# A change to a kernel

A Trainium2 kernel in raw Bass. Each change is traced through the code before it is run; then its result is given, and at the end why.

## The inputs

From the reference program:

~~~python
kernel_name = 'mk_adaln_d1_jaxref_r4_51b11c'
_drawn_inputs = setup_inputs
def setup_inputs(seed: int=0):
    np.random.seed(seed)
    _w = jnp.asarray
    def _L0_attn_setup():
        import jax, jax.numpy as jnp
        import numpy as np
        EMBED_DIM = 256
        NUM_HEADS = 16
        HEAD_DIM = EMBED_DIM // NUM_HEADS
        key = jax.random.key(seed)
        k1, k2, k3, k4 = jax.random.split(key, 4)
        B, S, D = (2, 512, EMBED_DIM)
        x = jax.random.normal(k1, (B, S, D), dtype=jnp.float32)
        xpos = jax.random.randint(k2, (B, S), 0, 512, dtype=jnp.int32)
        qkv_w = jax.random.normal(k3, (3 * D, D), dtype=jnp.float32) * D ** (-0.5)
        proj_w = jax.random.normal(k4, (D, D), dtype=jnp.float32) * D ** (-0.5)
        proj_b = jnp.zeros((D,), dtype=jnp.float32)
        return {'x': x, 'xpos': xpos, 'qkv_w': qkv_w, 'proj_w': proj_w, 'proj_b': proj_b}
    _L0_attn_in = _L0_attn_setup()
    def _L0_ffn_setup():
        import jax, jax.numpy as jnp
        import numpy as np
        B, T, D, H, R, N = (16, 256, 256, 64, 64, 8)
        key = jax.random.key(seed)
        ks = jax.random.split(key, 8)
        s = lambda k, shape, fan: jax.random.normal(k, shape, jnp.float32) / np.sqrt(fan)
        return {'x': jax.random.normal(ks[0], (B, T, D), jnp.float32), 'W_base': s(ks[1], (D, D), D), 'b_base': jnp.zeros((D,), jnp.float32), 'W_enc': s(ks[2], (N, D, H), D), 'b_enc': jnp.zeros((N, H), jnp.float32), 'W_dec': s(ks[3], (N, H, D), H), 'b_dec': jnp.zeros((N, D), jnp.float32), 'W_down': s(ks[4], (N, D, R), D), 'b_down': jnp.zeros((N, R), jnp.float32), 'W_up': s(ks[5], (N, R, D), R), 'b_up': jnp.zeros((N, D), jnp.float32), 'connected_idx': jnp.arange(N, dtype=jnp.int32)}
    _L0_ffn_in = _L0_ffn_setup()
    _L0_c = _w((lambda *s: np.random.randn(*s).astype(np.float32) * 0.05)(4, 256))
    _L0_wmod = _w((lambda *s: np.random.randn(*s).astype(np.float32) * 0.05)(256, 6 * 256) * 256 ** (-0.5))
    _d = {'L0_attn_x': _L0_attn_in['x'], 'L0_attn_xpos': _L0_attn_in['xpos'], 'L0_attn_qkv_w': _L0_attn_in['qkv_w'], 'L0_attn_proj_w': _L0_attn_in['proj_w'], 'L0_attn_proj_b': _L0_attn_in['proj_b'], 'L0_ffn_W_base': _L0_ffn_in['W_base'], 'L0_ffn_b_base': _L0_ffn_in['b_base'], 'L0_ffn_W_enc': _L0_ffn_in['W_enc'], 'L0_ffn_b_enc': _L0_ffn_in['b_enc'], 'L0_ffn_W_dec': _L0_ffn_in['W_dec'], 'L0_ffn_b_dec': _L0_ffn_in['b_dec'], 'L0_ffn_W_down': _L0_ffn_in['W_down'], 'L0_ffn_b_down': _L0_ffn_in['b_down'], 'L0_ffn_W_up': _L0_ffn_in['W_up'], 'L0_ffn_b_up': _L0_ffn_in['b_up'], 'L0_ffn_connected_idx': _L0_ffn_in['connected_idx'], 'L0_c': _L0_c, 'L0_wmod': _L0_wmod}
    _x0 = _d['L0_attn_x']
    _d['L0_attn_x'] = jax.random.normal(jax.random.fold_in(jax.random.key(seed), 1), (4, 1024, 256), dtype=_x0.dtype)
    del _x0
    return _d
def setup_inputs(seed=0):
    import zlib
    import numpy as np
    out = dict(_drawn_inputs(seed))
    spreads = {'L0_attn_proj_b': (0.0, 0.565),
     'L0_ffn_b_base': (0.0, 0.316),
     'L0_ffn_b_enc': (0.0, 0.1),
     'L0_ffn_b_dec': (0.0, 0.1),
     'L0_ffn_b_down': (0.0, 0.472),
     'L0_ffn_b_up': (0.0, 0.343)}
    factors = {'L0_attn_qkv_w': 2.818, 'L0_attn_proj_w': 2.766}
    for name, (base, spread) in spreads.items():
        noise = np.random.default_rng([zlib.crc32(name.encode()), seed]).standard_normal(out[name].shape)
        drawn = base * np.exp(spread * noise) if base else spread * noise
        out[name] = jnp.asarray(drawn.astype(out[name].dtype))
    for name, factor in factors.items():
        out[name] = (out[name] * factor).astype(out[name].dtype)
    return out
~~~

## The kernel

This version passes the check below. Parts that the changes do not touch are left out, as marked.

~~~python
from collections import Counter, deque
from contextlib import ExitStack
import concourse.bass as bass
from concourse import mybir
F = mybir.dt.float32
R = mybir.dt.float32r
I32 = mybir.dt.int32
U32 = mybir.dt.uint32
ACT = mybir.ActivationFunctionType
ALU = mybir.AluOpType
AX = mybir.AxisListType
NB, T, D = 4, 1024, 256
NH, HD = 16, 16
NE, H = 8, 64
QC = 48
QM = QC + 2
UB = 64
NU = UB * NB
NM = 32 * 8 * NB
EPS = 1e-5
PIECES = {"qk": 2, "v": 2, "proj": 2, "enc": 2, "gram": 6, "half": 3, "base": 2, "mid": 2,
          "out": 2, "ln2n": 2}
BANKED = {"modmm", "modT", "ln1turn", "qk", "v", "mturn", "oturn", "atturn", "proj", "xturn", "enc", "gram",
          "half", "base", "select", "mid", "out", "setupa", "setupb", "setupq", "setupc"}
SHORT = {"ln1turn", "mturn", "oturn", "atturn", "xturn", "select"}
QUIET = {"ln1load", "ln1s", "ln1n", "prep", "bn2", "ln2s", "ln2n", "xsq", "pick", "fetch"}
BURSTS = (3, 3, 2)
PLACE = (0, 1, 2, 0, 1, 2, 0, 1)
SHARE = 1.45
LEAD = 56
MB, EB, XB, SB = (0, 1, 2), (3, 4, 5), (6,), (5, 2)
SEQ = [(gi, c) for gi in range(4 * NB - 4) for c in range(2)]
SEQ += [(4 * NB - 4 + g, c) for g, c in ((0, 0), (1, 0), (0, 1), (2, 0), (3, 0), (1, 1), (2, 1), (3, 1))]
LAST = NB - 1
def plan():
    due = {}
    def at(u, *steps):
        due.setdefault(u, []).extend(steps)
    at(0, ("gates",))
    at(5, ("qk", 0, 1, 1, 0), ("qk", 0, 1, 1, 1))
    for b in range(NB + 1):
        B = UB * b
        if b >= 1:
            q = b - 1
            halves = ((B - 31, (0, 1)), (B, (2, 3))) if q == LAST else ((B + 3, (0, 1, 2, 3)),)
            for u, ks in halves:
                for th in sorted({k // 2 for k in ks}):
                    if q == LAST or th == 1:
                        at(u - 1, ("atturn", q, th), ("atturn", q, 2 + th))
                for k in ks:
                    at(u, ("proj", q, k), ("bn2", q, k), ("ln2s", q, k), ("ln2n", q, k), ("xsq", q, k))
                    at(u, ("xturn", q, k))
                for t in range(2 * ks[0], 2 * ks[-1] + 2):
                    at(u + 1, ("enc", q, t))
                for p in range(4):
                    at(u + 2, ("half", q, p, ks[0] // 2) if q == LAST else ("gram", q, p))
            at(B + 6, ("pick", q), ("select", q), ("fetch", q))
            if q == LAST:
                for k in range(4):
                    at(B + 6 if k > 1 else B - 10, ("base", q, k))
            for h in range(2):
                at(B + 7, ("mid", q, h), ("out", q, 2 * h), ("out", q, 2 * h + 1))
        if b < NB:
            if b:
                at(B + 0, ("qk", b, 1, 0, 0), ("qk", b, 1, 0, 1))
                at(B + (4 if b == LAST else 6), ("qk", b, 1, 1, 0), ("qk", b, 1, 1, 1))
            if b < LAST:
                at(B + 55, ("atturn", b, 0), ("atturn", b, 2))
            at(B + (36 if b == LAST else 60), ("prep", b))
        if b + 1 < NB:
            for k in range(4):
                at(B + 11, ("ln1load", b + 1, k), ("ln1s", b + 1, k), ("ln1n", b + 1, k), ("ln1turn", b + 1, k))
            at(B + 33, ("qk", b + 1, 0, 0, 0), ("qk", b + 1, 0, 0, 1))
            at(B + 38, ("qk", b + 1, 0, 1, 0), ("qk", b + 1, 0, 1, 1))
            at(B + 44 if b else B + 18, *(("v", b + 1, k) for k in range(4)))
    return due
def before(s):
    if len(s) == 1:
        return []
    kind, b, a = s[0], s[1], s[2:]
    if kind == "ln1load":
        return [(("ln1turn", b, a[0] - 1), 0)] if a[0] else []
    if kind == "ln1s":
        return [(("ln1load", b, a[0]), 1)]
    if kind == "ln1n":
        return [(("ln1s", b, a[0]), 1)]
    if kind == "ln1turn":
        return [(("ln1n", b, a[0]), 1)] + ([(("qk", b - 1, 1, 1, 1), 0)] if b else [])
    if kind == "qk":
        return [(("ln1turn", b, 2 * a[2] + i), 1) for i in range(2)]
    if kind == "v":
        return [(("ln1turn", b, a[0]), 1)]
    if kind == "atturn":
        return [(("oturn", turned(b, a[0])), 1)] + ([(("gram", b - 1, 3), 0)] if b else [])
    if kind == "prep":
        return [(("out", b - 1, 3), 1)] if b else []
    if kind == "proj":
        return [(("atturn", b, a[0] // 2 + i), 0) for i in (0, 2)] + [(("prep", b), 4)]
    if kind == "bn2":
        return [(("proj", b, a[0]), 0)]
    if kind == "ln2s":
        return [(("bn2", b, a[0]), 0)]
    if kind == "ln2n":
        return [(("ln2s", b, a[0]), 1)]
    if kind == "xsq":
        return [(("ln2n", b, a[0]), 1)]
    if kind == "xturn":
        return [(("ln2n", b, 2 * (a[0] // 2) + i), 1) for i in range(2)]
    if kind == "enc":
        return [(("xturn", b, 2 * (a[0] // 4) + i), 1) for i in range(2)]
    if kind == "gram":
        return [(("enc", b, t), 1) for t in range(8)]
    if kind == "half":
        return [(("enc", b, 4 * a[1] + t), 1) for t in range(4)]
    if kind == "base":
        return [(("xturn", b, 2 * (a[0] // 2) + i), 1) for i in range(2)]
    if kind == "pick":
        return [(("half", b, 3, 1) if b == LAST else ("gram", b, 3), 0)] + [(("xsq", b, k), 0) for k in range(4)]
    if kind == "select":
        return [(("pick", b), 1)]
    if kind == "fetch":
        return [(("select", b), 0)]
    if kind == "mid":
        return [(("fetch", b), 2)]
    if kind == "out":
        return [(("mid", b, a[0] // 2), 0)] + ([(("base", b, a[0]), 0)] if b == LAST else [])
    return []
def turned(b, k):
    return max(SEQ.index((4 * b + 2 * (k // 2) + i, k % 2)) for i in range(2))
def copies(n, w):
    return [("copy", n, w, g, i) for g in (0, 1) for i in range(12 if (n, w, g) == (0, 0, 0) else 6)]
def order():
    out = [("open",), ("ln1s", 0, 0), ("modmm", 0), ("ln1s", 0, 1), ("modT",)]
    out += [("ln1n", 0, 0), ("ln1turn", 0, 0), ("ln1s", 0, 2), ("ln1n", 0, 1), ("ln1turn", 0, 1)]
    out += [("ln1s", 0, 3), ("ln1n", 0, 2), ("ln1turn", 0, 2), ("ln1n", 0, 3), ("ln1turn", 0, 3)]
    for w in (1, 0):
        for half in range(2):
            out += [(("qk", 0, 0, w, half), p) for p in range(2)]
    q, k = copies(0, 0), copies(0, 1)
    out += k[:6] + q[:12] + k[6:] + q[12:]
    out += [(("v", 0, t), p) for t in range(4) for p in range(2)] + [("modmm", 1), ("modmm", 2)]
    beside = deque([[("setupa",)], [(("qk", 0, 1, 0, 0), p) for p in range(2)], [("setupb",)],
                    [(("qk", 0, 1, 0, 1), p) for p in range(2)], [("setupq",)], [("setupc",)]])
    for i in range(LEAD):
        out.append(("M", i))
        if i % 5 == 4 and beside:
            out += beside.popleft()
        if i == 31:
            out.append(("mmax", 0))
        if i == 37:
            out.append(("mturn", 0))
    due, m = plan(), LEAD
    moving, waiting, begun = deque(copies(1, 0)), {"short": [], "long": [], "quiet": []}, []
    done = {("ln1turn", 0, k): -9 for k in range(4)}
    def come(u):
        for s in due.get(u, ()):
            queue = waiting["short" if s[0] in SHORT else "quiet" if s[0] in QUIET else "long"]
            queue.insert(sum(w[0] == "qk" for w in queue) if s[0] == "qk" else len(queue), s)
    def next_of(queue, u):
        if queue == "long" and begun:
            return begun.pop()
        for s in waiting[queue]:
            if all(done.get(p, u + 1) + lag <= u for p, lag in before(s)):
                waiting[queue].remove(s)
                return (s, 0) if s[0] in PIECES else s
        return None
    def put(s, u):
        out.append(s)
        step, p = s if isinstance(s[0], tuple) else (s, 0)
        if p + 1 < PIECES.get(step[0], 1):
            if step[0] in QUIET:
                put((step, p + 1), u)
            else:
                begun.append((step, p + 1))
            return
        done[step] = u
        if step[0] == "qk" and step[4] == 1:
            moving.extend(copies(2 * step[1] + step[2], step[3]))
    def maximum():
        nonlocal m
        if m < NM:
            out.append(("M", m))
            m += 1
            if m % 32 == 0:
                out.append(("mmax", m // 32 - 1))
                waiting["short"].insert(0, ("mturn", m // 32 - 1))
    def long(u, credit):
        while credit >= 1:
            s = next_of("long", u)
            if s is None:
                break
            put(s, u)
            credit -= 1
            if not begun and m < NM:
                break
        return credit
    credit = 0.0
    for u0 in range(0, NU, 2):
        if u0 % 8 == 0 and u0:
            waiting["short"].append(("oturn", u0 // 8 - 1))
        come(u0)
        come(u0 + 1)
        tiles = deque((u0 + i // 4, i % 4) for i in range(8))
        for n, pairs in enumerate(BURSTS):
            u = u0 + 2 * n / 3
            if n == 2:
                short = [s for s in (next_of("short", u) for _ in range(2)) if s]
            for _ in range(pairs):
                out.append(("E", *tiles.popleft()))
                maximum()
            for _ in range(3 if u0 >= UB * LAST else 2):
                if moving:
                    out.append(moving.popleft())
            s = next_of("quiet", u)
            if s:
                put(s, u)
            if n == 0:
                if u0:
                    out += [("PV", u0 - 2), ("PV", u0 - 1)]
            else:
                if n == 2:
                    for s in short:
                        put(s, u)
                credit = long(u, min(credit + (SHARE if u0 < UB * LAST else 2), 2.5))
            s = next_of("quiet", u)
            if s:
                put(s, u)
    out += [("PV", NU - 2), ("PV", NU - 1)]
    waiting["short"].append(("oturn", NU // 8 - 1))
    u = NU
    while u < NU + 10 or any(waiting.values()) or begun:
        come(u)
        s = next_of("short", u)
        while s:
            put(s, u)
            s = next_of("short", u)
        for _ in range(2):
            s = next_of("long", u)
            if s:
                put(s, u)
        s = next_of("quiet", u)
        while s:
            put(s, u)
            s = next_of("quiet", u)
        u += 1
    return out
class Steps:
    def __init__(self):
        self.list, self.nth, self.turn = order(), {}, {}
        kinds, uses, at = Counter(), Counter(), {}
        begun, unfinished = False, None
        for n, s in enumerate(self.list):
            s, piece = s if isinstance(s[0], tuple) else (s, 0)
            if s == unfinished and piece == PIECES[s[0]] - 1:
                unfinished = None
            if s in self.nth:
                continue
            kinds[s[0]] += 1
            self.nth[s] = kinds[s[0]]
            begun = begun or s[0] == "M"
            if s[0] == "E":
                bank = EB[PLACE[4 * (s[1] % 2) + s[2]]]
            elif s[0] == "M":
                bank = s[1] % 5 if s[1] < LEAD else MB[PLACE[(s[1] - LEAD) % 8]]
            elif s[0] in BANKED:
                late = kinds["PV"] == NU
                taken = self.turn[unfinished][0] if unfinished else None
                free = range(7)
                if begun and not late:
                    free = (5, 6) if not kinds["E"] else SB if s[0] in SHORT else XB if kinds["M"] < NM else XB + MB[:2]
                bank = min((i for i in free if i != taken), key=lambda x: at.get(x, -1))
                if s[0] in PIECES:
                    unfinished = s
            else:
                continue
            at[bank] = n
            self.turn[s] = (bank, uses[bank])
            uses[bank] += 1
class Link:
    def __init__(self, sem):
        self.sem, self.n = sem, 0
    def up(self):
        self.n += 1
        return self.sem, 1
    def now(self):
        return self.sem, self.n
class Waits:
    def __init__(self, e):
        self.e, self.seen = e, {}
    def wait_ge(self, sem, n):
        if n > self.seen.get(id(sem), 0):
            self.seen[id(sem)] = n
            self.e.wait_ge(sem, n)
def adaln_block(nc, x, wqkvT, wpT, pb, wbase, bbase, wenc, benc, bencc, wdec, wdecT, bdecT,
                wdown, bdown, wup, bup, cidx, cT, wmod, consts, out):
    ctx = ExitStack()
    with ctx:
        def sb(name, shape, dt=F):
            return ctx.enter_context(nc.sbuf_tensor(name, shape, dt))
        def sem(name):
            return ctx.enter_context(nc.semaphore(name))
        pM = ctx.enter_context(nc.psum_tensor("pM", [128, 3, 512], F))
        pE = ctx.enter_context(nc.psum_tensor("pE", [128, 3, 512], F))
        pO = ctx.enter_context(nc.psum_tensor("pO", [128, 512], F))
        pX = ctx.enter_context(nc.psum_tensor("pX", [128, 512], F))
        modd = nc.dram_tensor("modd", [NB, 6 * D], F, kind="Internal").ap()
        QO = sb("QO", [128, 2, 4, T], R)
        KO = sb("KO", [128, 2, 4, T], R)
        V = sb("V", [128, 2, 8, NH, HD + 1])
        P = sb("P", [128, 3, 4, 512])
        hi = sb("hi", [128, T], R)
        lo = sb("lo", [128, T], R)
        osb = sb("osb", [128, 512])
        Atok = sb("Atok", [128, 8, D])
        xin = sb("xin", [128, 2, D])
        h1T = sb("h1T", [128, 2, T])
        h2T = sb("h2T", [128, 2, T])
        x2 = sb("x2", [128, 8, D])
        X = sb("X", [128, 8, D + 2])
        Hb = sb("Hb", [128, 8, 512])
        mid = sb("mid", [128, 512])
        wqkv_s = sb("wqkv_s", [128, 2, 3 * D])
        wp_s = sb("wp_s", [128, 2, D])
        wpg = sb("wpg", [128, 2, D])
        wb_s = sb("wb_s", [128, 2, D])
        wbg = sb("wbg", [128, 2, D])
        wenc_s = sb("wenc_s", [128, 2, 512])
        wd = sb("wd", [128, 4, D + 2])
        ww = sb("ww", [128, 4, 128])
        wdn = sb("wdn", [128, 2, H])
        bdn = sb("bdn", [H, 1])
        wug = sb("wug", [H + 1, D])
        bbr = sb("bbr", [H + 1, D])
        bc = sb("bc", [128, 4, D])
        pbb = sb("pbb", [128, D])
        nbe = sb("nbe", [128, 512])
        cst = sb("cst", [128, 138])
        cT_s = sb("cT_s", [128, 2, NB])
        sg = sb("sg", [128, 3, 2 * NB])
        modT = sb("modT", [128, 4, NB])
        ones = sb("ones", [128, 8])
        st1 = sb("st1", [128, 4, 2, 6])
        mv1 = sb("mv1", [128, 4, 2, 2])
        rs1 = sb("rs1", [128, 4, 2, 2])
        st2 = sb("st2", [128, 8, 6])
        mv2 = sb("mv2", [128, 8, 2])
        rs2 = sb("rs2", [128, 2, 8])
        nh = sb("nh", [128, 8])
        mx = sb("mx", [128, 2, 16, 2])
        mxc = sb("mxc", [128, 16])
        mhl = sb("mhl", [128, 2, 32])
        mh = sb("mh", [128, 16], R)
        mT = sb("mT", [32, 2, 128])
        rec = sb("rec", [128, 4, 4])
        junk = sb("junk", [128, 258])
        junk2 = sb("junk2", [128, 256])
        accC = sb("accC", [128, 2, 4])
        accA = sb("accA", [128, 2, 4])
        ps = sb("ps", [128, 4])
        pl8 = sb("pl8", [128, 4, 2])
        xsq = sb("xsq", [128, 8])
        xsq1 = sb("xsq1", [128, 1])
        xbar = sb("xbar", [128, 2, 2])
        bT = sb("bT", [128, 2, 8])
        bTm = sb("bTm", [128, 2, 8])
        bTq = sb("bTq", [128, 2, 8])
        be = sb("be", [128, 4, 8])
        bec = sb("bec", [128, 4])
        bdT = sb("bdT", [128, 2, 8])
        trow = sb("trow", [1, 8])
        connf = sb("connf", [1, 8])
        conni = sb("conni", [1, 8], I32)
        sel = sb("sel", [1, 8, 8])
        selu = sb("selu", [1, 8], U32)
        seli = sb("seli", [1, 1], I32)
        ident = cst[:, 0:128]
        bmask = cst[:, 128:130]
        iota8 = cst[0:1, 130:138]
        wmod_s = Hb[:, 0:6, :].rearrange("p a b -> p (a b)").rearrange("p (c n) -> p c n", c=2)
        wdT_s = Hb[:, 6:8, :]
        AT = Hb[:, 0:4, :].rearrange("p a b -> p (a b)").rearrange("p (c n) -> p c n", c=2)
        gt = Atok[0:NB, 0:4, :].rearrange("p (a b) n -> p a b n", a=2)
        modr = X[0:NB, :, :].rearrange("p a b -> p (a b)")
        c8 = cT_s[:, :, :].rearrange("p a b -> p (a b)")
        pf = P[0:2, 0:2, :, :].rearrange("p a b n -> p (a b n)")
        x_tiles = x.rearrange("b (t p) d -> b p t d", p=128)
        out_tiles = out.rearrange("b (t p) d -> b p t d", p=128)
        wmod_c = wmod.rearrange("(c p) n -> p c n", p=128)
        S = Steps()
        nth, turn = S.nth, S.turn
        s_full = [sem(f"full{i}") for i in range(7)]
        s_free = [sem(f"free{i}") for i in range(7)]
        s_pv = sem("pv")
        s_sgexp, s_hi, s_osb, s_xsq, s_alink = (sem(n) for n in ("sgexp", "hi", "osb", "xsq", "alink"))
        s_sg, s_ca, s_modT, s_gates, s_zero = (sem(n) for n in ("sg", "ca", "modT", "gates", "zero"))
        s_mv1, s_xn0, s_mxc, s_mv2, s_X = (sem(n) for n in ("mv1", "xn0", "mxc", "mv2", "X"))
        s_be, s_bT, s_nbe, s_pl, s_pick, s_idx, s_vlink = (
            sem(n) for n in ("be", "bT", "nbe", "pl", "pick", "idx", "vlink"))
        s_fill, s_rs1, s_xn, s_mhl, s_rs2 = (sem(n) for n in ("fill", "rs1", "xn", "mhl", "rs2"))
        s_wpg, s_x2, s_xone, s_wug, s_plink = (sem(n) for n in ("wpg", "x2", "xone", "wug", "plink"))
        d_cst, d_cT, d_wmod0, d_wmod1, d_wqkv, d_kone, d_modd = (
            sem("d_" + n) for n in ("cst", "cT", "wmod0", "wmod1", "wqkv", "kone", "modd"))
        d_xin0 = [sem(f"d_xin{k}") for k in range(4)]
        d_xin, d_bc, d_x2, d_sel, d_out = (sem("d_" + n) for n in ("xin", "bc", "x2", "sel", "out"))
        d_w = [sem(f"d_w{i}") for i in range(11)]
        d_op = [[[sem(f"d_op{w}{slot}{g}") for g in range(2)] for slot in range(2)] for w in range(2)]
        d_q0 = [sem(f"d_q0{c}") for c in range(2)]
        d_op0 = [sem(f"d_opp{g}") for g in range(2)]
        d_m = [[sem(f"d_m{i}{j}") for j in range(4)] for i in range(2)]
        def bank(s):
            i = turn[s][0]
            return pM[:, i, :] if i < 3 else pE[:, i - 3, :] if i < 6 else pX[:, :]
        def vacant(s):
            i, n = turn[s]
            return s_free[i], n
        def full(*s):
            i, n = turn[s]
            return s_full[i], n + 1
        def emptied(*s):
            i, n = turn[s]
            return s_free[i], n + 1
        def fills(s):
            return s_full[turn[s][0]], 1
        def empties(s):
            return s_free[turn[s][0]], 1
        def landed(n, w, g, c=1):
            if (n, w, g) == (0, 0, 0):
                return d_q0[c], 16 * 6
            if n == 0 and w == 1:
                return d_op0[g], 16 * 6
            uses = n // 2 + 1 - (n % 2 == 0 and (w == 1 or g == 0))
            return d_op[w][n % 2][g], 16 * 6 * uses
        def rows_of(b):
            return h1T if b == LAST else AT
        def operand(buf, gi, j, rows, sl):
            base = 64 * (j % 2)
            return buf[base:base + rows, (gi // 2) % 2, 2 * (gi % 2) + j // 2, sl]
        def maximum(i):
            hq, k = divmod(i, 32)
            jp, r = divmod(k, 16)
            return hq, 2 * jp + 1 - r % 2, r // 4, r // 2 % 2
        def move(w, slot, g, i, src, sl=slice(0, T)):
            par, r = divmod(i, 3)
            row, p0 = 32 * (2 * g + par), 64 * par + 16 * r
            dst = (KO if w else QO)[p0:p0 + 16, slot, 2 * g:2 * g + 2, sl]
            return dst.bitcast(F), src[r][row:row + 32, sl].bitcast(F)
        def tokens(b, k):
            return xin[:, :, :] if b else x2[:, 2 * k:2 * k + 2, :]
        def halves(o, w, b):
            if (b, o, w) == (0, 0, 1):
                return h2T[:, 0, :].bitcast(R), h2T[:, 1, :].bitcast(R)
            return hi, lo
        def step(s):
            return s if isinstance(s[0], tuple) else (s, 0)
        def tensor(e):
            pe = Waits(e)
            def mm(o, lhsT, rhs, start=True, stop=True):
                return e.matmul(o, lhsT, rhs, start=start, stop=stop)
            for s in S.list:
                s, piece = step(s)
                kind = s[0]
                if s in turn and piece == 0:
                    pe.wait_ge(*vacant(s))
                    o = bank(s)
# ... lines 465 to 475 left out
                elif kind == "M":
# ... lines 477 to 482 left out
                    mm(o, operand(QO, gi, j, QC, slice(q0, q0 + 128)),
                       operand(KO, gi, j, QC, slice(512 * kh, 512 * kh + 512))).then_inc(*fills(s))
                elif kind == "PV":
                    u = s[1]
                    gi, kb, b = SEQ[u // 8][0], u % 8, u // UB
# ... lines 488 to 520 left out
                elif kind == "ln1turn":
# ... lines 522 to 527 left out
                    a.then_inc(*fills(s))
                elif kind == "qk":
                    b, oc, w, half = s[1:]
                    r0 = 256 * w + 128 * oc
# ... lines 532 to 627 left out
                elif kind == "select":
                    b = s[1]
                    L = o[0:1, 0:8]
# ... lines 631 to 637 left out
                    mm(L, xsq1[:, 0:1], ones[:, :], False, False)
                    pe.wait_ge(*emptied("setupq"))
                    mm(L, ones[0:1, 0:1], trow[:, :], False, True).then_inc(*fills(s))
                elif kind == "mid":
# ... lines 642 to 648 left out
                elif kind == "out":
# ... lines 650 to 660 left out
                    if t == 1:
                        a.then_inc(*fills(s))
                elif kind == "setupa":
                    pe.wait_ge(s_be, 1)
                    pe.wait_ge(d_w[0], 16)
# ... lines 666 to 669 left out
                    a.then_inc(*fills(s))
                elif kind == "setupb":
                    pe.wait_ge(s_bT, 1)
                    pe.wait_ge(d_w[1], 16)
# ... lines 674 to 677 left out
                    a.then_inc(*fills(s))
                elif kind == "setupq":
                    pe.wait_ge(s_bT, 3)
                    for c in range(2):
                        a = mm(o[0:1, 0:8], ones[:, 0:1], bTq[:, c, :], c == 0, c == 1)
                    a.then_inc(*fills(s))
                elif kind == "setupc":
                    for p in range(4):
                        for c in range(2):
# ... lines 687 to 689 left out
        def scalar(e):
# ... lines 691 to 693 left out
            for s in S.list:
                s, piece = step(s)
                kind = s[0]
                last = piece == PIECES.get(kind, 1) - 1
                if kind == "E":
                    u, j = s[1:]
# ... lines 700 to 704 left out
                    e.activation(P[:, u % 3, j, :], bank(s), ACT.Exp).then_inc(*empties(s))
                elif kind == "PV" and s[1] % 8 == 7:
                    hq = s[1] // 8
                    if hq:
# ... lines 709 to 725 left out
                elif kind == "ln1turn":
                    b, k = s[1:]
                    if b:
                        act.wait_ge(*full("qk", b - 1, 1, 1, 1))
                    act.wait_ge(s_modT, 1)
                    act.wait_ge(*full(*s))
# ... lines 732 to 734 left out
                    a.then_inc(*empties(s))
                elif kind == "qk" and last:
                    b, oc, w, half = s[1:]
                    n = 2 * b + oc
                    if (n, w) != (0, 0) and (n, w) != (0, 1):
                        m, v = (n, 0) if w else (n - 1, 1)
                        m, v = (0, 0) if (m, v) == (0, 1) else (m, v)
# ... lines 742 to 746 left out
                    e.activation(halves(oc, w, b)[0][:, cs], bank(s), ACT.Copy,
                                 scale=1.0 if w else 0.25).then_inc(s_hi, 1)
                elif kind == "v" and last:
                    b, k = s[1:]
                    if b >= 2:
# ... lines 752 to 757 left out
                elif kind == "atturn":
                    b, k = s[1:]
                    c, th = k // 2, k % 2
                    if b < LAST:
                        act.wait_ge(*(full("gram", b - 1, 3) if b else full("setupc")))
                    else:
                        act.wait_ge(*full("qk", b, 1, 1, 1))
                        act.wait_ge(*full("v", b, 3))
                    act.wait_ge(*full(*s))
# ... lines 767 to 777 left out
                elif kind == "xturn":
# ... lines 779 to 787 left out
                    e.activation(h2T[:, c, 512 * th:512 * th + 512], bank(s), ACT.Identity,
                                 accum_out=xbar[:, c, th:th + 1]).then_inc(*empties(s))
                elif kind == "mid" and last:
                    b, h = s[1:]
                    if (b, h) != (0, 0):
# ... lines 793 to 797 left out
        def vector(e):
# ... lines 799 to 802 left out
            for s in S.list:
                s, piece = step(s)
                kind = s[0]
                last = piece == PIECES.get(kind, 1) - 1
                if kind == "M":
                    hq, j, qb, kh = maximum(s[1])
# ... lines 809 to 814 left out
                elif kind == "mmax":
# ... lines 816 to 818 left out
                    if hq:
                        dve.wait_ge(s_mhl, hq)
                    e.tensor_tensor(mxc[:, :], v[:, :, 0], v[:, :, 1], ALU.min).then_inc(s_mxc, 1)
                elif kind == "oturn":
                    hq = s[1]
# ... lines 824 to 846 left out
                elif kind == "modT":
# ... lines 848 to 851 left out
                    e.engine_nop().then_inc(s_modT, 1)
                elif kind == "modmm" and s[1] == 0:
                    dve.wait_ge(*emptied(*s))
                    e.tensor_scalar(modr[:, 256:512], modr[:, 256:512], 1.0, None, ALU.add).then_inc(s_ca, 1)
                elif kind == "gates":
                    dve.wait_ge(*emptied("modmm", 1))
                    dve.wait_ge(*emptied("modmm", 2))
# ... lines 859 to 870 left out
                elif kind == "ln1s":
# ... lines 872 to 883 left out
                    a.then_inc(s_mv1, 1)
                elif kind == "ln1n" and s[1] == 0:
                    k = s[2]
                    xt = tokens(0, k)
# ... lines 888 to 891 left out
                    a.then_inc(s_xn0, 1)
                elif kind == "qk" and last:
                    b, oc, w, half = s[1:]
                    hi_, lo_ = halves(oc, w, b)
                    cs = slice(512 * half, 512 * half + 512)
                    dve.wait_ge(s_hi, nth[s])
                    e.scalar_tensor_tensor(out=lo_[:, cs], in0=bank(s), scalar=1.0 if w else 0.25,
                                           in1=hi_[:, cs].bitcast(F), op0=ALU.mult,
                                           op1=ALU.subtract).then_inc(*empties(s))
                elif kind == "proj" and last:
                    b, k = s[1:]
                    sl = x2[:, 2 * k:2 * k + 2, :]
# ... lines 904 to 912 left out
                elif kind == "ln2s":
# ... lines 914 to 917 left out
                    a.then_inc(s_mv2, 1)
                elif kind == "ln2n" and piece < 2:
                    b, k = s[1:]
                    dve.wait_ge(s_rs2, nth["ln2s", b, k])
# ... lines 922 to 932 left out
                    else:
# ... lines 934 to 938 left out
                        a.then_inc(s_X, 1)
                elif kind == "enc" and last:
                    b, t = s[1:]
                    dve.wait_ge(s_nbe, 1)
# ... lines 943 to 947 left out
                    e.tensor_tensor(Hb[:, t, :], bank(s), nbe[:, :], ALU.max).then_inc(*empties(s))
                elif kind in ("gram", "half") and last:
                    b, p, th = s[1:] if kind == "half" else (*s[1:], 0)
                    dve.wait_ge(*full(*s))
# ... lines 952 to 957 left out
                    dve.wait_ge(*emptied(*s))
                elif kind == "base" and last:
                    b, k = s[1:]
                    sl = x2[:, 2 * k:2 * k + 2, :]
# ... lines 962 to 980 left out
                elif kind == "select":
# ... lines 982 to 1002 left out
                    dve.wait_ge(*link.now())
                    e.tensor_scalar(seli[:, :], sel[:, 5, 2:3], 0.0, 7.0, ALU.max, ALU.min).then_inc(s_idx, 1)
                elif kind == "out" and last:
                    b, k = s[1:]
                    sl = x2[:, 2 * k:2 * k + 2, :]
# ... lines 1008 to 1010 left out
                    e.tensor_tensor(sl, bank(s).rearrange("p (t n) -> p t n", t=2), sl,
                                    ALU.add).then_inc(*empties(s))
                elif kind == "setupa":
                    e.memset(be[:, :, :], 0.0).then_inc(*link.up())
                    dve.wait_ge(*link.now())
# ... lines 1016 to 1031 left out
                    e.tensor_scalar(nbe[:, :], nbe[:, :], -1.0, None, ALU.mult).then_inc(s_nbe, 1)
                elif kind == "setupb":
                    dve.wait_ge(*full(*s))
                    for p in range(4):
# ... lines 1036 to 1041 left out
                    e.tensor_scalar(wd[:, :, 0:D], wd[:, :, 0:D], -2.0, None, ALU.mult).then_inc(*link.up())
                elif kind == "setupq":
                    dve.wait_ge(*full(*s))
                    e.tensor_scalar(trow[:, :], bank(s)[0:1, 0:8], float(T), None, ALU.mult).then_inc(*empties(s))
                elif kind == "setupc":
                    dve.wait_ge(*full(*s))
                    for k in range(2):
# ... lines 1049 to 1052 left out
        def gpsimd(e):
# ... lines 1054 to 1059 left out
            for s in S.list:
                s, piece = step(s)
                kind = s[0]
                if kind == "ln1s":
# ... lines 1064 to 1067 left out
                    e.tensor_tensor(rs1[:, k, 1, :], rs1[:, k, 0, :], nh[:, 0:2], ALU.pow).then_inc(s_rs1, 1)
                elif kind == "ln1n" and s[1]:
                    b, k = s[1:]
                    xt = tokens(b, k)
# ... lines 1072 to 1075 left out
                    a.then_inc(s_xn, 1)
                elif kind == "copy" and s[1:4] == (0, 1, 0):
                    n, w, g, i = s[1:]
                    pool.wait_ge(*emptied("qk", 0, 0, 1, 0))
                    pool.wait_ge(*emptied("qk", 0, 0, 1, 1))
                    pool.wait_ge(d_kone, 64)
                    hi_, lo_ = halves(0, 1, 0)
# ... lines 1083 to 1133 left out
        def sync(e):
# ... lines 1135 to 1156 left out
            for s in S.list:
                s, piece = step(s)
                kind = s[0]
                if kind == "copy" and s[1:4] != (0, 1, 0):
                    n, w, g, i = s[1:]
                    b, oc = divmod(n, 2)
                    slot = n % 2
                    hi_, lo_ = halves(oc, w, b)
                    src = (hi_, lo_, hi_) if w else (hi_, hi_, lo_)
                    sp.wait_ge(*emptied("qk", b, oc, w, 0))
                    sp.wait_ge(*emptied("qk", b, oc, w, 1))
                    sp.wait_ge(d_kone, 64)
                    if n >= 2:
# ... lines 1170 to 1175 left out
                elif kind == "mturn":
# ... lines 1177 to 1179 left out
                    for j in range(4):
                        p0, row = 64 * (j % 2) + QC, 8 * (2 * (j % 2) + j // 2)
                        dst = QO[p0:p0 + 2, (gi // 2) % 2, 2 * (gi % 2) + j // 2, 512 * c:512 * c + 512]
                        e.dma_start(dst.rearrange("p (a b) -> p a b", a=4).bitcast(F),
                                    mT[row:row + 8, hq % 2, :]).then_inc(d_m[hq % 2][j], 16)
                elif kind == "gates":
                    sp.wait_ge(s_gates, 1)
                    e.dma_start(modd, modr[:, 0:6 * D]).then_inc(d_modd, 16)
# ... lines 1188 to 1204 left out
                elif kind == "fetch":
# ... lines 1206 to 1215 left out
                    e.dma_start(wug[H:H + 1, :], bup[bass.ds(v, 1), :]).then_inc(d_sel, 16)
                elif kind == "out" and piece == 1:
                    b, k = s[1:]
                    sp.wait_ge(*emptied(*s))
# ... lines 1220 to 1227 left out
def kernel(**inputs):
# ... lines 1229 to 1241 left out
    wqkvT = g["L0_attn_qkv_w"].T
    qk = wqkvT[:, :2 * D].reshape(D, 2, 2, 2, 2, 2, HD).transpose(0, 1, 2, 3, 5, 6, 4).reshape(D, 2 * D)
    arrays = [
        ("x", g["L0_attn_x"]), ("wqkvT", np.concatenate([qk, wqkvT[:, 2 * D:]], 1)), ("wpT", g["L0_attn_proj_w"].T),
        ("pb", g["L0_attn_proj_b"].reshape(1, D)), ("wbase", g[p + "W_base"]),
        ("bbase", g[p + "b_base"].reshape(1, D)), ("wenc", wenc), ("benc", benc),
# ... lines 1248 to 1254 left out
    args = [nc.dram_tensor(n, a.shape, mybir.dt.from_np(a.dtype), kind="ExternalInput").ap()
            for n, a in arrays.items()]
    out = nc.dram_tensor("out_0", (NB, T, D), F, kind="ExternalOutput").ap()
# ... lines 1258 to 1261 left out
~~~

## The check

Each version is built for the chip and then run in the instruction-level simulator with its race detector on. The run must end, and the outputs must be finite and agree with the reference within bounds. A version can fail by a data race, a semaphore race, a deadlock, NaN or inf, wrong values, a read of memory that it has not written, or a refusal by the build. The simulator fills memory that was never written with NaN and refuses most reads of bytes that still belong to an earlier tile.

## Change 1, to the kernel above

~~~diff
--- before.py
+++ after.py
@@ -27,8 +27,9 @@
 BURSTS = (3, 3, 2)
 PLACE = (0, 1, 2, 0, 1, 2, 0, 1)
 SHARE = 1.45
-LEAD = 56
+LEAD = 48
 MB, EB, XB, SB = (0, 1, 2), (3, 4, 5), (6,), (5, 2)
+SETUP = {"setupb": [(("setupa",), 1)], "setupq": [(("setupb",), 1)], "setupc": [(("setupq",), 0)]}
 SEQ = [(gi, c) for gi in range(4 * NB - 4) for c in range(2)]
 SEQ += [(4 * NB - 4 + g, c) for g, c in ((0, 0), (1, 0), (0, 1), (2, 0), (3, 0), (1, 1), (2, 1), (3, 1))]
 LAST = NB - 1
@@ -36,8 +37,10 @@
     due = {}
     def at(u, *steps):
         due.setdefault(u, []).extend(steps)
-    at(0, ("gates",))
-    at(5, ("qk", 0, 1, 1, 0), ("qk", 0, 1, 1, 1))
+    at(0, ("qk", 0, 1, 0, 0), ("qk", 0, 1, 0, 1))
+    at(6, ("qk", 0, 1, 1, 0), ("qk", 0, 1, 1, 1))
+    at(4, ("gates",))
+    at(8, ("setupa",), ("setupb",), ("setupq",), ("setupc",))
     for b in range(NB + 1):
         B = UB * b
         if b >= 1:
@@ -76,7 +79,7 @@
     return due
 def before(s):
     if len(s) == 1:
-        return []
+        return SETUP.get(s[0], [])
     kind, b, a = s[0], s[1], s[2:]
     if kind == "ln1load":
         return [(("ln1turn", b, a[0] - 1), 0)] if a[0] else []
@@ -139,18 +142,14 @@
     q, k = copies(0, 0), copies(0, 1)
     out += k[:6] + q[:12] + k[6:] + q[12:]
     out += [(("v", 0, t), p) for t in range(4) for p in range(2)] + [("modmm", 1), ("modmm", 2)]
-    beside = deque([[("setupa",)], [(("qk", 0, 1, 0, 0), p) for p in range(2)], [("setupb",)],
-                    [(("qk", 0, 1, 0, 1), p) for p in range(2)], [("setupq",)], [("setupc",)]])
     for i in range(LEAD):
         out.append(("M", i))
-        if i % 5 == 4 and beside:
-            out += beside.popleft()
         if i == 31:
             out.append(("mmax", 0))
-        if i == 37:
+        if i == 34:
             out.append(("mturn", 0))
     due, m = plan(), LEAD
-    moving, waiting, begun = deque(copies(1, 0)), {"short": [], "long": [], "quiet": []}, []
+    moving, waiting, begun = deque(), {"short": [], "long": [], "quiet": []}, []
     done = {("ln1turn", 0, k): -9 for k in range(4)}
     def come(u):
         for s in due.get(u, ()):
@@ -164,6 +163,8 @@
                 waiting[queue].remove(s)
                 return (s, 0) if s[0] in PIECES else s
         return None
+    def ready(u):
+        return len(begun) + sum(all(done.get(p, u + 1) + lag <= u for p, lag in before(s)) for s in waiting["long"])
     def put(s, u):
         out.append(s)
         step, p = s if isinstance(s[0], tuple) else (s, 0)
@@ -216,11 +217,17 @@
                 put(s, u)
             if n == 0:
                 if u0:
-                    out += [("PV", u0 - 2), ("PV", u0 - 1)]
+                    out.append(("PV", u0 - 2))
+                    later = m < NM and ready(u) < 2
+                    if not later:
+                        out.append(("PV", u0 - 1))
             else:
                 if n == 2:
                     for s in short:
                         put(s, u)
+                elif u0 and later:
+                    out.append(("PV", u0 - 1))
+                    credit = min(credit, 1 - SHARE)
                 credit = long(u, min(credit + (SHARE if u0 < UB * LAST else 2), 2.5))
             s = next_of("quiet", u)
             if s:
~~~

### Trace

1. Hunks in order.
 - Constants: `LEAD` goes 56 → 48, and a `SETUP` dependency table is added. This touches the `M` banks and the list positions of `mmax`/`mturn`.
 - `plan`: `qk(0,1,0,*)` due at 0, `gates` at 4, `qk(0,1,1,*)` at 6, the four setups at 8.
 - `before`: one-element steps read `SETUP`.
 - `order` lead loop: `beside` is gone and `mturn 0` follows M 34. `moving` starts empty.
 - `ready(u)` is new.
 - Main loop: `PV(u0-1)` may move from n=0 to n=1, and the credit is then reset. This touches P slots, pO, `s_pv` and `osb`.

2. Do the names resolve? `before(("gates",))` gives `[]`. `("setupb",)` gives `[(("setupa",), 1)]`. `done[step]` stores the same one-element tuples, since `put` sees a string in `s[0]`. `later` is set only when `u0` is nonzero, and `elif u0 and later` short-circuits at `u0=0`. No undefined name.

3. Are all copies of (1,0) still queued? The initial `deque(copies(1, 0))` is gone. `put` extends `moving` when `qk(0,1,0,1)` finishes (`step[4] == 1`), with n = 0+1 and w = 0. Each copy is queued exactly once, so the DMA counts used by `landed` are unchanged.

4. Banks. LEAD M 0..47 use `i % 5`. M 48 takes `PLACE[0]`, bank 0, and E(0,0) takes bank 3. `mturn 0` falls before any E and gets (5,6). `turn` is rebuilt from the list, so `vacant` and `full` follow. Setups now come with E begun, so `free = XB`, bank 6 only. Could `taken` empty that choice? `next_of("long")` pops `begun` first, so no long step starts beside an unfinished one. Shorts choose from (5,2). `min` always has an element.

5. Is each maximum in time in the list? At the start of u0, m = 48 + 4·u0. `mmax 1` comes when m = 64, the last tile of u0=2. `short` had been taken already, so `mturn 1` lands in u0=4, n=2, before E(8). Generally mturn hq is at u0 = 8hq−4 and E(8hq) at 8hq. The last, hq 31, is at 244 against 248. Order holds, with less time for the DMA but no missing producer.

6. P slots. Tiles at n=1 are (u0,3), (u0+1,0), (u0+1,1). E(u0+1) overwrites slot (u0−2)%3, whose reader `PV(u0-2)` stays at n=0. E(u0) overwrites the slot of PV(u0−3), at the latest n=1 of the previous pass. For u0=8: E(9,0) needs PV(6), already listed. PV(7) comes after E(9,1) and reads slot 1, while E(9) writes slot 0. E(10), which takes slot 1, follows. The exact ACT wait is left out; the order any true dependency needs is backwards in the list.

7. pO and osb. PV(7) is now at u0=8, n=1. `oturn 0` is put at n=2, after it. PV(8), which restarts pO, is at u0=10. No reversed order. At the tail both last PVs are emitted before the final `oturn`.

8. First scheduler trips.
 - u0=0: n=1 credit 1.45 puts qk half 0 piece 0, n=2 credit 1.9 puts piece 1, leaving 0.9.
 - u0=2: `ready`=1, so `later`. Credit becomes −0.45+1.45=1.0, half 1 piece 0, then piece 1 at n=2. Twelve copies join `moving`.
 - u0=4: six copies and `gates`; credit 1.45 remains.
 - u0=6: `ready`=2. At n=1, after ten copies have gone out, credit 2.5 puts both pieces of `qk(0,1,1,0)`.

9. Suspicion: ACT at `qk(0,1,1,0)` overwrites `hi` and must await landed(1,0), yet two copies stand later in the list. Can sync reach them? Between are E, M and possible quiet steps; `ln1load` is due only at 11. The pops at n=2 precede any short such as `mturn`. Copies with n=1 wait on qk(0,1,0,*) being emptied, earlier, and on `d_kone`. Sync reaches them, so no cycle.

10. The same hazard in the last batch, where mturn 25 now sits at u0=196, n=2, and qk(3,1,1,*) is due at 196. If the copies of (7,0) stayed behind that mturn, sync would wait on work behind blocked ACT and DVE. That needs qk(3,1,0,1) to finish as late as 194 n=2. By hand from 128, assuming little carry-in: encs 140–151, grams 152–174, then v, mid and out 174–189. The last of these pieces is at 188 n=2. At 190 nothing is ready; at 192 the rule gives two pieces at n=1 and two at n=2. Twelve copies then go nine in 194 and three at 196 n=0, all before qk(3,1,1,0). The cycle does not form, with a margin of about two units.

11. Batch 1, same question: qk(1,1,0,1) ends at 66 n=2 at worst. Copies: six in 68, four in 70 by n=1, two at 70 n=2 before the shorts. qk(1,1,1,0) ends at 70 n=1 at the earliest. Sync gets past, as in step 9.

12. Setups. `qk(0,1,1,1)` ends at 8 n=1, setupa at 8 n=2 (9.33). setupb waits until 10.33 and goes at 10 n=1. setupq and setupc follow from 12. PE waits such as `s_bT, 1` are met by the DVE at an earlier or the same step, in the same relative order. `atturn` of batch 0, due at 55, waits on `full("setupc")`, far earlier. Hb[6:8] (`wdT_s`) is first overwritten by `enc` after 64, so the late read is still of live bytes. AT uses Hb[0:4] only. `nbe` and `ww` are used after 64.

13. gates at u0=4 uses modr (X) and gt (Atok). `oturn 0`, the natural first Atok writer, is at u0=8, n=2, and `prep(0)` at 60. The scratch is free in list order. The DVE gates details are partly left out. `qk(0,1,1,1)` at 8 precedes `ln1turn` of batch 1, due from 11.

14. n=1 operands: copies of (1,1) drain by about u0=12, and M 128 is at u0=20. This is ahead of need.

15. The edit is a re-ordering of a list that regenerates its own counts. The riskiest access is the `hi` overwrite of step 10, closed by the pops in `if moving: out.append(moving.popleft())` before 196 n=1. A deadlock from a tighter carry-in is the residual risk, then an unseen wait that relied on the old order. A pass is expected.

Verdict before the run: it passes the check (chance of passing: 83 in 100).

### Result

The version passed the check.

## Why change 1 passed

A near version failed with a data race:

~~~text
RaceCondition: Single-core race (core 0)
WRITE(QO) without proper synchronization with prior op WRITE(QO) that updates d_op010 to 16, but this WRITE only waited on d_op010 >= 0. Both are SDMA packets (numbered per (queue, engine) ring, over the whole run, in the order their producers registered them): prior is packets on HWDGE queue of SP (qSPDynamicHW) engines 0,1,2,3,4,5,6,7,8,9,10,11,12,13,14,15 (#50 on engine 0); current is packets on HWDGE queue of SP (qSPDynamicHW) engines 0,1,2,3,4,5,6,7,8,9,10,11,12,13,14,15 (#62 on engine 0): same ring (engine 0), but no packet from #50 up to (not including) #62 carries DMB or WB, and a bit  [cut]
[cut]
~~~

From that version to this one:

~~~diff
--- before.py
+++ after.py
@@ -40,5 +40,6 @@
     at(0, ("qk", 0, 1, 0, 0), ("qk", 0, 1, 0, 1))
     at(6, ("qk", 0, 1, 1, 0), ("qk", 0, 1, 1, 1))
-    at(8, ("gates",), ("setupa",), ("setupb",), ("setupq",), ("setupc",))
+    at(4, ("gates",))
+    at(8, ("setupa",), ("setupb",), ("setupq",), ("setupc",))
     for b in range(NB + 1):
         B = UB * b
@@ -149,5 +150,5 @@
             out.append(("mturn", 0))
     due, m = plan(), LEAD
-    moving, waiting, begun = deque(copies(1, 0)), {"short": [], "long": [], "quiet": []}, []
+    moving, waiting, begun = deque(), {"short": [], "long": [], "quiet": []}, []
     done = {("ln1turn", 0, k): -9 for k in range(4)}
     def come(u):
@@ -163,4 +164,6 @@
                 return (s, 0) if s[0] in PIECES else s
         return None
+    def ready(u):
+        return len(begun) + sum(all(done.get(p, u + 1) + lag <= u for p, lag in before(s)) for s in waiting["long"])
     def put(s, u):
         out.append(s)
@@ -216,5 +219,5 @@
                 if u0:
                     out.append(("PV", u0 - 2))
-                    later = m < NM and len(begun) + len(waiting["long"]) < 2
+                    later = m < NM and ready(u) < 2
                     if not later:
                         out.append(("PV", u0 - 1))
~~~

The easiest place to break was ownership of the `copies(1, 0)` DMAs. `beside` used to append the `qk(0,1,0,*)` pieces directly with `out +=`. `put` never saw them, so the seed `deque(copies(1, 0))` was their only source, and that protected the original kernel. Change 1 schedules those steps through `put`, where finishing `qk(0,1,0,1)` runs `moving.extend(copies(2 * step[1] + step[2], step[3]))`. The seed must therefore go, and `moving` starts as `deque()`.

The near version kept the seed, so each of the twelve copies was listed twice. The message fits. `d_op010` is w=0, slot 1, g=0, and the prior write updates it to 16, as the first such copy does. The second write is ring entry #62 against #50, exactly twelve later. Both write `QO`, and the later one waited only for `d_op010 >= 0`. That the pair is copy i=0 and its duplicate is likely, since the message does not name the steps.

The deciding rule comes from the message and the Trainium skill's DMA page: sharing a ring does not order two DMA writes, and a wait on the completion semaphore does. The code also expects one batch here: `landed` asks for 16 * 6 = 96, a count that duplicates could help fill. The `gates` and `ready` edits do not explain this message.

The trace in hindsight. Step 3 decided it: the seed is gone and `put` queues the copies once, so the counts used by `landed` stay right. Step 15 ranked the `hi` overwrite as the riskiest access instead; the near run's failure was in the area that step 3 closed. Steps 6 and 7 misplace one `PV`. At u0=8, piece 1 of `qk(0,1,1,1)` is in `begun` and `setupa` is ready, so `ready(u)` is 2, `later` is false, and PV(7) stays at n=0, ahead of E(8,3) and E(9,1). Their conclusions stand, since the earlier place still comes before E(10) and before `oturn 0`. The other recounts hold: mturn 31 at 244, ten copies out before `qk(0,1,1,0)`, M 128 at u0=20. Step 10 rested on a hand estimate of the load from 128 with little carry-in, and steps 6, 12 and 13 on partly left-out waits. The pass settles in the simulator the cycle doubt of step 10 and the unseen waits. Nothing was run on a chip.

To carry over. When steps move from a hand-written list into a scheduler whose `put` enqueues follow-up DMAs, check that any queue seeded with those same DMAs is emptied, so that each is issued once and its semaphore total still matches.
